# A change to a kernel

A Trainium2 kernel in raw Bass. Each change is traced through the code before it is run; then its result is given, and at the end why.

## The inputs

From the reference program:

~~~python
kernel_name = 'mk_hybrid_d1_jaxref_r4_ea9ce1'
~~~

The reference program's inputs, by name, type and shape:

~~~text
L0_attn_a_x: float32 [4, 1024, 512]
L0_attn_a_in_proj_w: float32 [2192, 512]
L0_attn_a_conv_w: float32 [1152, 4]
L0_attn_a_conv_b: float32 [1152]
L0_attn_a_dt_bias: float32 [16]
L0_attn_a_A_log: float32 [16]
L0_attn_a_D: float32 [16]
L0_attn_a_norm_w: float32 [1024]
L0_attn_a_out_proj_w: float32 [512, 1024]
L0_attn_b_in_proj_w: float32 [512, 2368]
L0_attn_b_conv_w: float32 [1280, 4]
L0_attn_b_conv_b: float32 [1280]
L0_attn_b_A_log: float32 [64]
L0_attn_b_D: float32 [64]
L0_attn_b_dt_bias: float32 [64]
L0_attn_b_norm_w: float32 [1024]
L0_attn_b_out_proj_w: float32 [1024, 512]
L0_ffn_in_gamma: float32 [512]
L0_ffn_in_beta: float32 [512]
L0_ffn_agg_w: float32 [512, 512]
L0_ffn_agg_b: float32 [512]
L0_ffn_pn_gamma: float32 [512]
L0_ffn_pn_beta: float32 [512]
L0_ffn_d1_w: float32 [512, 2048]
L0_ffn_d1_b: float32 [2048]
L0_ffn_d2_w: float32 [2048, 512]
L0_ffn_d2_b: float32 [512]
L0_ffn_bc_w: float32 [512, 512]
L0_ffn_bc_b: float32 [512]
L0_ffn_gate_w: float32 [512, 512]
L0_ffn_gate_b: float32 [512]
L0_ffn_out_gamma: float32 [512]
L0_ffn_out_beta: float32 [512]
~~~

## The kernel

This version passes the check below. Parts that the changes do not touch are left out, as marked.

~~~python
from contextlib import ExitStack
import concourse.bass as bass
from concourse import mybir
F32 = mybir.dt.float32
F32R = mybir.dt.float32r
BF16 = mybir.dt.bfloat16
ALU = mybir.AluOpType
ACT = mybir.ActivationFunctionType
P = 128
DM = 512
KD = DM // P
E = 1024
KE = E // P
BATCH, SEQ = 4, 1024
TOK = BATCH * SEQ
SUP = 256
# ... lines 17 to 22 left out
FREE = 2
# ... lines 24 to 50 left out
        self.tag, self.H, self.HP, self.N = tag, heads, head_dim, state
# ... lines 52 to 56 left out
        self.rows = P
# ... lines 58 to 69 left out
def arenas(nc, ctx):
    words = {"w": KD * (2 * E + 2 * P + 64), "cv": 10 * SUP, "pre": 10 * (HALO + SUP), "z": KE * SUP, "x": 4 * DM}
    return {k: ctx.enter_context(nc.sbuf_tensor(f"shared_{k}", [P, n], F32)) for k, n in words.items()}
# ... lines 73 to 111 left out
        self.x_loaded, self.var_ready, self.r0_ready, self.xn_ready = (
            signals(k) for k in ("x_loaded", "var_ready", "r0_ready", "xn_ready"))
# ... lines 114 to 129 left out
def build_constants(nc, ctx, ffn_w, mixers, weights, arena, mixer_signals, x_src):
    def sb(name, shape, dt=F32):
        return ctx.enter_context(nc.sbuf_tensor(name, shape, dt))
    c = {}
    c["ident"] = sb("ident", [P, P])
    c["tri_le"] = sb("tri_le", [P, P])
    c["tri_gt"] = sb("tri_gt", [P, P])
    c["ones"] = sb("ones", [P, P])
# ... lines 138 to 142 left out
    c["l_row"], c["s_row"] = sb("l_row", [P, 1]), sb("s_row", [P, 1])
# ... lines 144 to 158 left out
    with nc.Block() as block:
# ... lines 160 to 199 left out
        def _(dve):
            dve.wait_ge(made, c["steps"])
            nc.vector.tensor_reduce(c["of_head"][:], hd[:].rearrange("p o e c -> p (o e) c"), mybir.AxisListType.X, ALU.add).then_inc(built, 1)
            nc.vector.tensor_reduce(c["low_row"][:], low[:].rearrange("p a b -> p (a b)"), mybir.AxisListType.X, ALU.add
                                    ).then_inc(built, 1)
            nc.vector.tensor_reduce(c["l_row"][:], lrow[:].rearrange("p a b -> p (a b)"), mybir.AxisListType.X, ALU.add
                                    ).then_inc(built, 1)
            nc.vector.tensor_reduce(c["quad_row"][:], c["ident"][:].rearrange("p (q e) -> p e q", e=32)[:, 0:1, :],
                                    mybir.AxisListType.X, ALU.add).then_inc(built, 1)
            dve.wait_ge(built, 4)
            nc.vector.tensor_scalar(c["sign_row"][:], c["low_row"][:], -2.0, 1.0, ALU.mult, ALU.add).then_inc(built, 1)
            nc.vector.tensor_scalar(c["s_row"][:], c["l_row"][:], -1.0, 1.0, ALU.mult, ALU.add).then_inc(built, 1)
# ... lines 212 to 219 left out
def mixer_phase(nc, sig, before, cfg, c, arena, later, psum, x_src, x_dst, w):
    H, HP, N, NS = cfg.H, cfg.HP, cfg.N, cfg.slots
    NB = len(cfg.blocks)
    NSET, R, ND = cfg.sets, cfg.rows, cfg.copies
    FOLD = 2 * N == P
# ... lines 225 to 227 left out
    ident, tri_le, tri_gt, ones = c["ident"], c["tri_le"], c["tri_gt"], c["ones"]
# ... lines 229 to 231 left out
    with ctx:
        def sb(name, shape, dt=F32):
            return ctx.enter_context(nc.sbuf_tensor(f"{cfg.tag}_{name}", shape, dt))
        x_in, w_in = mixer_inputs(arena, cfg)
        w_out = sb("w_out", [P, KE, DM])
        conv_w, conv_b, norm_w, dt_bias, a_log, d_skip = (c["vectors"][cfg.tag][k] for k in (
# ... lines 238 to 246 left out
        cv = cut(arena["cv"], 0, NB, SUP)
        xs = sb("xs", [P, KE, SUP])
        bcs = sb("bcs", [P, 2, SUP])
        z_raw = cut(arena["z"], 0, KE, SUP)
        zs = sb("zs", [P, KE, SUP])
# ... lines 252 to 255 left out
        xt = sb("xt", [P, 2, E])
        bt = sb("bt", [P, 2, N])
        xdt = sb("xdt", [P, 2, H // 2, 48]) if PADDED else sb("xdt", [P, 2, H, HP])
        cs3 = sb("cs3", [P, 3, 2, H])
        e3 = sb("e3", [P, 3, 2, H])
        gt = sb("gt", [P, 2, P])
# ... lines 262 to 269 stand in the diff
        yz = sb("yz", [P, KE, P])
        sq = sb("sq", [P, KE, P])
        rs = sb("rs", [P, P])
        rv, rr, rt = sb("rv", [P, 1]), sb("rr", [P, 1]), sb("rt", [P, 1])
        kcol = sb("kcol", [P, 1])
        carrier = sb("carrier", [P, 1])
        work, seg, ybank = psum["work"], psum["seg"], psum["y"]
        xbc_loaded, z_loaded, out_loaded = sig("xbc_loaded"), sig("z_loaded"), sig("out_loaded")
        conv_scaled, w_out_ready = sig("conv_scaled"), sig("w_out_ready")
        setup_v = sig("setup_v")
# ... lines 280 to 287 left out
        xn_ready = sig("xn_ready")
        work_full = sig("work_full")
        xnT_ready = sig("xnT_ready")
        raw_ready = sig("raw_ready")
# ... lines 292 to 294 left out
        conv_done = sig("conv_done")
        halo_done = sig("halo_done")
        z_ready = sig("z_ready")
        silu_done = sig("silu_done")
        zs_done = sig("zs_done")
        xt_ready = sig("xt_ready")
        bt_ready = sig("bt_ready")
        aa_ready = sig("aa_ready")
        xdt_done = sig("xdt_done")
        cs3_ready = sig("cs3_ready")
        hilo_ready = sig("hilo_ready")
# ... lines 306 to 309 left out
        e3_ready = sig("e3_ready")
# ... lines 311 to 316 stand in the diff
        xw_ready = sig("xw_ready")
        dec_done = sig("dec_done")
        state_ready = sig("state_ready")
        seg_full = sig("seg_full")
        seg_taken = sig("seg_taken")
        exp_done = sig("exp_done")
        m_ready = sig("m_ready")
        ydiag_done = sig("ydiag_done")
        y1_added = sig("y1_added")
        yz_done = sig("yz_done")
# ... lines 327 to 334 left out
        fill0, fill1 = spread(["dt"] + blocks, NS), spread(["z1", "z2"], NS)
        if NP > 2:
            fill1 = [[], [], [], ["z1"], [], ["z2"]] + [[]] * (NS - 6)
        b_and_g = ["BG"] if FOLD else ["BT", "GT"]
# ... lines 339 to 344 stand in the diff
                    + ["ident0", "small1"])
        def schedule(prev, nxt):
            steps = head(prev, nxt)
            for p in range(NP):
                steps += fill0[2 * p] if nxt else []
                steps += [f"seg0.{p + 1}"] if p + 1 < NP else []
                steps += fill0[2 * p + 1] if nxt else []
                if p + 1 == NP:
# ... lines 353 to 366 stand in the diff
        def unit_bank(p, k):
# ... lines 368 to 370 left out
        Z_ORDER = ["z0a", "z0b", "z1", "z2", "zza", "zzb"]
        Z_BLOCKS = {"z0a": (0,), "z0b": (1,), "z1": (2, 3), "z2": (4, 5), "zza": (6,), "zzb": (7,)}
# ... lines 373 to 379 stand in the diff
                                            for a in ((False, True), (True, True), (True, False)))
        assert len(loop_uses) % 2 == 0
        assert first_uses[-2:] == loop_uses[-2:] == (["small0"] + state_steps(1))[-2:]
        class Section:
# ... lines 384 to 388 left out
            def bank(self, name):
# ... lines 390 to 409 left out
        def freed(eng, name, i, n):
            if name[:3] == "xnT":
                eng.wait_ge(xnT_ready, FREE + n * 2 + int(name[3]) + 1)
            elif name == "dt":
                eng.wait_ge(raw_ready, FREE + n + 1)
# ... lines 415 to 420 left out
            elif name[:2] == "xT":
                eng.wait_ge(xt_ready, FREE + i * 4 + int(name[2]) + 1)
# ... lines 423 to 431 left out
            elif name == "small0":
                eng.wait_ge(hilo_ready, FREE + n * 2 + 1)
            elif name == "small1":
                eng.wait_ge(hilo_ready, FREE + i * 2 + 2)
            elif name[:4] == "yoff":
                eng.wait_ge(y1_ready, FREE + i * 4 + 2 * int(name[4]) + "ab".index(name[5]) + 1)
            elif name[:5] == "state":
                eng.wait_ge(state_ready, FREE + i * 4 + 2 * int(name[5]) + (2 if FOLD else "ab".index(name[6]) + 1))
# ... lines 440 to 447 left out
        with nc.Block() as block:
# ... lines 449 to 505 left out
            def _(pe):
# ... lines 507 to 516 left out
                def use(name, sec):
# ... lines 518 to 524 left out
                    bank = sec.bank(name)
                    if name[:3] == "xnT":
                        j = int(name[3])
                        pe.wait_ge(xn_ready, FREE + 2 * n + j + 1)
# ... lines 529 to 543 left out
                    elif name[:2] == "xT":
                        j, half = divmod(int(name[2]), 2)
                        pe.wait_ge(silu_done, FREE + 2 * i + 1)
# ... lines 547 to 549 left out
                    elif name in ("BT", "BG"):
                        pe.wait_ge(silu_done, FREE + 2 * i + 2)
# ... lines 552 to 562 left out
                    elif name == "GT":
                        pe.wait_ge(silu_done, FREE + 2 * i + 2)
                        mm = b_times_c(bank)
                    elif name[:5] == "small":
# ... lines 567 to 569 left out
                        for k in range(NSET):
                            for d in range(ND):
                                mm = nc.tensor.matmul(bank[d * P // ND:(d + 1) * P // ND, k * P:(k + 1) * P],
                                                      aa[:, d, j, 4 * k:min(NS, 4 * k + 4)].rearrange(
                                                          "p g a e -> p (g a e)"), tri_le[:], start=True, stop=True)
# ... lines 575 to 586 stand in the diff
                        if FOLD:
                            for q in range(2):
                                mm = nc.tensor.matmul(bank[q * N:(q + 1) * N, :], bt[:, j, :],
# ... lines 590 to 594 left out
                    elif name in ("rs0", "prs"):
                        pe.wait_ge(sq_done, FREE + 2 * (2 * i + (name == "rs0")))
# ... lines 597 to 600 left out
                    elif name in ("rt0", "prt"):
                        pe.wait_ge(rs_ready, FREE + 2 * i + (name == "rt0"))
                        mm = nc.tensor.matmul(bank[:, 0:1], rs[:], c["quad_row"][:], start=True, stop=True)
                    else:
                        pe.wait_ge(yz_done, FREE + 2 * (2 * i + (name == "out0")))
                        if isinstance(i, int) and i == 0:
                            pe.wait_ge(w_out_ready, 1)
                        for k in range(KE):
                            mm = nc.tensor.matmul(bank[:, :], yz[:, k, :], w_out[:, k, :],
                                                  start=(k == 0), stop=(k == KE - 1))
                    mm.then_inc(work_full, 1)
                def seg_unit(tile, p):
# ... lines 613 to 618 stand in the diff
                                              rhs[p // 2][r:r + 32, 4 * half:4 * half + 4, :].rearrange("p h l -> p (h l)"),
                                              start=True, stop=True)
                        if k % 2 == 1:
                            mm.then_inc(seg_full, 1)
                def ydiag_slot(tile, j, s):
                    pe.wait_ge(m_ready, FREE + tile * NS + s + 1)
# ... lines 625 to 632 left out
                    else:
                        for b in range(4):
                            for q in range(2):
                                mm = nc.tensor.matmul(ybank[64 * q:64 * q + 64, (4 * s + b) * P:(4 * s + b + 1) * P],
                                                      xdt[:, j, 8 * s + 2 * b + q, :],
# ... lines 638 to 643 stand in the diff
                    if not cfg.gate_first:
                        pe.wait_ge(sq_done, FREE + 2 * tile)
                    for b in range(KE):
                        mm = nc.tensor.matmul(ybank[:, b * P:(b + 1) * P], y1[:, b * P:(b + 1) * P], ident[:],
                                              start=(b % 4 == 0), stop=False, is_transpose=True,
                                              skip_group_check=True)
                    mm.then_inc(y1_added, 1)
                def run(sec, steps):
                    for name in steps:
                        if is_use(name):
# ... lines 654 to 659 stand in the diff
                            if kind[:3] == "seg":
                                seg_unit(2 * sec.i + j, int(s))
                            else:
                                if s == "0":
# ... lines 664 to 669 stand in the diff
                pe.wait_ge(z_loaded, 16)
                run(prologue(), pro_steps[-6:])
# ... lines 672 to 677 left out
                pe.wait_ge(exp_done, FREE + 2 * NSUP * NS)
                keep_running(nc, seg[0], ident, 10)
            @block.scalar
            def _(act):
                steps = Steps()
                def link(ins):
                    ins.then_inc(a_chain, 1)
                    act.wait_ge(a_chain, steps.next())
                def xnT_copy(sec, j):
                    act.wait_ge(work_full, sec.full(f"xnT{j}"))
                    nc.scalar.copy(xnT[:, :, j * P:(j + 1) * P],
                                   sec.bank(f"xnT{j}")[:, :].rearrange("p (k t) -> p k t", k=KD)
                                   ).then_inc(xnT_ready, 1)
# ... lines 691 to 694 left out
                def block_copy(sec, b):
                    m = cfg.blocks[b][1]
                    act.wait_ge(work_full, sec.full(f"blk{b}"))
                    if b == 0:
                        act.wait_ge(halo_done, FREE + sec.n)
                    bank = sec.bank(f"blk{b}")
# ... lines 701 to 703 left out
                def z_copy(sec, name):
                    got = Z_BLOCKS[name]
                    act.wait_ge(work_full, sec.full(name))
                    nc.scalar.copy(z_raw[:, got[0]:got[-1] + 1, :],
                                   sec.bank(name)[:, 0:len(got) * SUP].rearrange("p (b t) -> p b t", t=SUP)
                                   ).then_inc(z_ready, 1)
                def silus(sec):
# ... lines 711 to 718 stand in the diff
                    else:
                        nc.scalar.activation(bcs[:], cv[:, KE:NB, :], ACT.Silu).then_inc(silu_done, 1)
                def gate_silu(i):
                    act.wait_ge(yz_done, FREE + 4 * i)
                    act.wait_ge(z_ready, FREE + 6 * i + 6)
                    nc.scalar.activation(zs[:], z_raw[:], ACT.Silu, scale=cfg.gate_scale
                                         ).then_inc(zs_done, 1)
                    nc.scalar.preload_act_table_set(EXP_LN_TABLE)
                def xt_copy(sec, k):
# ... lines 728 to 734 stand in the diff
                def bt_copy(sec):
                    act.wait_ge(work_full, sec.full(b_and_g[0]))
                    act.wait_ge(state_ready, FREE + 4 * sec.i)
                    nc.scalar.copy(bt[:].rearrange("p j n -> p (j n)"), sec.bank(b_and_g[0])[:, 0:2 * N]
                                   ).then_inc(bt_ready, 1)
# ... lines 740 to 747 stand in the diff
                    act.wait_ge(ydiag_done, FREE + 2 + tile * NS + s - 3)
                    nc.scalar.activation(decay[:, slot_buffer(j, s)].rearrange("p h l -> p (h l)"),
                                         seg[s % 2][:, :], ACT.Relu, scale=-1.0).then_inc(seg_taken, 1)
                def slot_exp(sec, j, s):
                    tile = 2 * sec.i + j
                    act.wait_ge(seg_taken, FREE + tile * NS + s + 1)
                    d = decay[:, slot_buffer(j, s)].rearrange("p h l -> p (h l)")
                    nc.scalar.activation(d, d, ACT.Exp, scale=-1.0).then_inc(exp_done, 1)
                def square(tile):
                    for half in range(2):
                        cols = slice(half * 4, half * 4 + 4)
                        act.wait_ge(yz_done, FREE + 2 * tile + half + 1)
# ... lines 760 to 763 left out
                        nc.scalar.activation(sq[:, cols, :], src, ACT.Square).then_inc(sq_done, 1)
                def out_rsqrt(tile):
                    act.wait_ge(rv_ready, FREE + tile + 1)
                    act.wait_ge(out_done, FREE + tile)
                    link(nc.scalar.activation(rr[:], rv[:], ACT.Ln))
                    nc.scalar.activation(rr[:], rr[:], ACT.Exp, scale=-0.5).then_inc(r1_ready, 1)
# ... lines 770 to 777 left out
                def supertile(sec, prev, nxt):
# ... lines 779 to 782 left out
                    bt_copy(sec)
                    if prev:
# ... lines 785 to 799 stand in the diff
                        if nxt:
                            fills(sec, fill0[2 * p])
# ... lines 802 to 811 left out
                    if nxt:
# ... lines 813 to 823 stand in the diff
                        if p + 1 < NP:
# ... lines 825 to 833 left out
                for s in (xnT_ready, tap_ready, z_ready, silu_done, xt_ready, bt_ready, seg_taken, exp_done, sq_done,
                          e3_ready):
                    act.sem_inc(s, FREE)
# ... lines 837 to 840 left out
                act.wait_ge(setup_v, 1)
                nc.scalar.activation(a_low[:], a_low[:], ACT.Exp)
                nc.scalar.activation(a_high[:], a_high[:], ACT.Exp).then_inc(setup_a, 1)
# ... lines 844 to 864 left out
            def _(dve):
                steps = Steps()
                def link(ins):
                    ins.then_inc(v_chain, 1)
                    dve.wait_ge(v_chain, steps.next())
                def norm_stats(n):
# ... lines 871 to 876 left out
                    nc.vector.tensor_scalar(ln_v[:], mv[:, :, 1], LN_EPS, None, ALU.add).then_inc(var_ready, 1)
# ... lines 878 to 936 left out
                def make_xdt(sec, j):
# ... lines 938 to 941 left out
                    dve.wait_ge(xt_ready, FREE + 4 * i + 2 * j + 2)
                    if PADDED:
# ... lines 944 to 949 left out
                        ins.then_inc(xdt_done, 1)
                    else:
                        nc.vector.tensor_tensor(xdt[:, j], xt[:, j, :].rearrange("p (h q) -> p h q", h=H),
                                                dt[:, j, :].unsqueeze(2).to_broadcast([P, H, HP]), ALU.mult
                                                ).then_inc(xdt_done, 1)
# ... lines 955 to 959 left out
                def masked_gt(sec):
                    dve.wait_ge(work_full, sec.full(b_and_g[-1]))
                    if FOLD:
                        dve.wait_ge(bt_ready, FREE + sec.i + 1)
                    dve.wait_ge(m_ready, FREE + 2 * sec.i * NS)
# ... lines 965 to 967 left out
                def small_sums(sec, j):
# ... lines 969 to 972 left out
                    nc.vector.scalar_tensor_tensor(out=flat[1], in0=sums_of, scalar=c["low_row"][0:R],
                                                   in1=flat[0].bitcast(F32), op0=ALU.mult, op1=ALU.add
                                                   ).then_inc(hilo_ready, 1)
                def exponent_sides(tile):
                    flat = [t[0:R].rearrange("p k l -> p (k l)") for t in (parts, l_side)]
                    dve.wait_ge(hilo_ready, FREE + tile + 1)
                    dve.wait_ge(exp_done, FREE + tile * NS)
                    nc.vector.tensor_scalar(flat[1], flat[0], c["l_row"][0:R], c["s_row"][0:R], ALU.mult, ALU.add
                                            ).then_inc(l_side_ready, 1)
                    nc.vector.tensor_scalar(lhs[0:R, 0:NSET, :].rearrange("p k l -> p (k l)"), flat[0],
                                            c["s_row"][0:R], c["l_row"][0:R], ALU.mult, ALU.add).then_inc(lhs_ready, 1)
# ... lines 984 to 987 left out
                def from_state(sec, j):
                    tile = 2 * sec.i + j
                    for q in range(2):
                        name = f"yoff{j}" + "ab"[q]
                        dve.wait_ge(work_full, sec.full(name))
                        if q == 0:
                            if j == 0:
                                dve.wait_ge(kept, FREE + sec.i + 1)
                            dve.wait_ge(e3_ready, FREE + sec.i + 1)
                            dve.wait_ge(y1_added, FREE + tile)
                        hh = H // 2
                        nc.vector.tensor_tensor(y1[:, q * 512:(q + 1) * 512].rearrange("p (h q) -> p h q", h=hh),
# ... lines 1000 to 1005 stand in the diff
                    if s == 0 and j == 0:
                        dve.wait_ge(gt_ready, sec.i + 1)
                    d = decay[:, slot_buffer(j, s)]
                    nc.vector.tensor_tensor(d, d, gt[:, j].unsqueeze(1).to_broadcast([P, 8, P]), ALU.mult
                                            ).then_inc(m_ready, 1)
                def state_add(sec, j):
                    tile = 2 * sec.i + j
                    dve.wait_ge(dec_done, FREE + tile + 1)
                    if FOLD:
                        dve.wait_ge(work_full, sec.full(f"state{j}"))
                        nc.vector.tensor_tensor(state[:], state[:], sec.bank(f"state{j}")[:, :], ALU.add
                                                ).then_inc(state_ready, 2)
                        return
                    for q in range(2):
                        name = f"state{j}" + "ab"[q]
                        dve.wait_ge(work_full, sec.full(name))
                        half = state[0:N, q * 512:(q + 1) * 512]
                        nc.vector.tensor_tensor(half, half, sec.bank(name)[0:N, :], ALU.add
                                                ).then_inc(state_ready, 1)
                def gate(sec, j):
# ... lines 1026 to 1031 stand in the diff
                        nc.vector.tensor_tensor(yz[:, cols, :],
                                                ybank[:, half * 512:(half + 1) * 512].rearrange("p (b t) -> p b t", b=4),
                                                zs[:, cols, j * P:(j + 1) * P], ALU.mult).then_inc(yz_done, 1)
                def square_sums(sec, name):
                    dve.wait_ge(work_full, sec.full(name))
                    nc.vector.tensor_copy(rs[:], sec.bank(name)[:, 0:P]).then_inc(rs_ready, 1)
                def rms_var(sec, name):
                    dve.wait_ge(work_full, sec.full(name))
                    nc.vector.tensor_scalar(rv[:], sec.bank(name)[:, 0:1], 1.0 / E, cfg.eps, ALU.mult, ALU.add
                                            ).then_inc(rv_ready, 1)
                def out_scale(tile):
                    dve.wait_ge(r1_ready, tile + 1)
                    newton_rsqrt_column(nc, link, rr[:], rv[:], rt[:])
                def out_add(sec, name, i, j):
                    dve.wait_ge(res_loaded[j], 16 * i + 16)
                    dve.wait_ge(work_full, sec.full(name))
                    nc.vector.scalar_tensor_tensor(out=x_res[:, j, :], in0=sec.bank(name)[:, :], scalar=rr[:],
                                                   in1=x_res[:, j, :], op0=ALU.mult, op1=ALU.add
                                                   ).then_inc(out_done, 1)
# ... lines 1051 to 1056 left out
                def supertile(sec, prev, nxt):
                    i = sec.i
                    masked_gt(sec)
# ... lines 1060 to 1074 stand in the diff
                        norm_into_w_out()
                    for p in range(NP):
                        for g in (2 * p, 2 * p + 1):
                            if nxt and "dt" in fill0[g]:
# ... lines 1079 to 1089 left out
                            elif g % 2 == 0:
                                exponent_sides(2 * i + 1)
                    if NP == 1:
# ... lines 1093 to 1104 stand in the diff
                        keep_column(sec)
                    for p in range(NP):
# ... lines 1107 to 1115 left out
                        small_sums(sec, 0)
                    state_add(sec, 1)
# ... lines 1118 to 1130 stand in the diff
                if cfg.conv_scale != 1.0:
                    nc.vector.tensor_scalar(conv_w[:], conv_w[:], cfg.conv_scale, None, ALU.mult).then_inc(conv_scaled, 1)
                else:
                    dve.sem_inc(conv_scaled, 1)
# ... lines 1135 to 1138 left out
                dve.sem_inc(y1_added, FREE)
# ... lines 1140 to 1167 left out
            def _(pool):
# ... lines 1169 to 1176 left out
                def tile_steps(i, j, ln=None):
# ... lines 1178 to 1181 left out
                    if j == 0:
                        pool.wait_ge(kcol_ready, i + 1)
# ... lines 1184 to 1187 left out
                        if FOLD:
                            pool.wait_ge(dec_done, FREE + tile)
                            for q in range(2):
                                rows, heads = slice(q * N, (q + 1) * N), slice(q * H // 2, (q + 1) * H // 2)
                                one = ones[rows, 0:H].rearrange("p (j h) -> p j h", j=2)
# ... lines 1193 to 1206 stand in the diff
                        xw4 = xw[:].rearrange("p (h o q) -> p h o q", o=2, q=HP)
                        e4 = e3[:, 1, j, :].rearrange("p (h o) -> p h o", o=2)
# ... lines 1209 to 1212 left out
                    else:
                        nc.gpsimd.tensor_tensor(xw[:].rearrange("p (h q) -> p h q", h=H), xdt[:, j],
# ... lines 1215 to 1220 stand in the diff
                                            decays.unsqueeze(2).to_broadcast([P, H // 2 if FOLD else H, HP]), ALU.mult
                                            ).then_inc(dec_done, 1)
                    if ln is not None:
                        norm_rsqrt(ln)
                for s in (skip_done, y1x_ready, dec_done, kept, xw_ready, folded):
# ... lines 1226 to 1231 stand in the diff
                    tile_steps(r + 1, 0)
                    tile_steps(r + 1, 1, ln=r + 3)
# ... lines 1234 to 1236 left out
def ffn_phase(nc, sig, before, tag, c, arena, following, psum, x_src, x_dst, w):
# ... lines 1238 to 1243 left out
    GT = NT * P
    GROUPS = TOK // GT
    AHEAD = 3
# ... lines 1247 to 1252 left out
    ident = c["ident"]
# ... lines 1254 to 1256 left out
    with ctx:
        def sb(name, shape, dt=F32):
            return ctx.enter_context(nc.sbuf_tensor(f"{tag}_{name}", shape, dt))
# ... lines 1260 to 1267 left out
        own = [(sb(f"x1T{k}", [P, KD, GT]), sb(f"gate{k}", [P, KD, GT])) for k in range(AHEAD)]
# ... lines 1269 to 1288 left out
        seg, ybank, work = psum["seg"], psum["y"], psum["work"]
# ... lines 1290 to 1314 left out
        gate_full, gate_taken, raw_ready = sig("gate_full"), sig("gate_taken"), sig("raw_ready")
# ... lines 1316 to 1318 left out
        with nc.Block() as block:
# ... lines 1320 to 1704 left out
            def _(pool):
# ... lines 1706 to 1723 left out
                def out_scale(n):
                    pool.wait_ge(stats2_ready, n + 1)
                    if n >= 1:
                        pool.wait_ge(done, NT * n)
                    link(nc.gpsimd.tensor_scalar(v_out[:], mv2[:, :, 1], EPS, None, ALU.add))
                    nc.gpsimd.tensor_tensor(r_out[:], v_out[:], root[:], ALU.pow).then_inc(r_out_ready, 1)
# ... lines 1730 to 1753 left out
def build(nc, out, **a):
# ... lines 1755 to 1763 left out
    with ExitStack() as ctx:
        psum = {
            "work": [ctx.enter_context(nc.psum_tensor(f"work{k}", [P, 512], F32)) for k in range(2)],
            "seg": [ctx.enter_context(nc.psum_tensor(f"seg{k}", [P, 1024], F32)) for k in range(2)],
            "y": ctx.enter_context(nc.psum_tensor("y", [P, 1024], F32)),
# ... lines 1769 to 1803 left out
~~~

## The check

Each version is built for the chip and then run in the instruction-level simulator with its race detector on. The run must end, and the outputs must be finite and agree with the reference within bounds. A version can fail by a data race, a semaphore race, a deadlock, NaN or inf, wrong values, a read of memory that it has not written, or a refusal by the build. The simulator fills memory that was never written with NaN and refuses most reads of bytes that still belong to an earlier tile.

## Change 1, to the kernel above

~~~diff
--- before.py
+++ after.py
@@ -262,8 +262,12 @@
         hi = sb("hi", [P, NSET, P], F32R)
         parts, l_side = sb("parts", [P, NSET, P]), sb("l_side", [P, NSET, P])
         decay = sb("decay", [P, DECAYS, 8, P])
-        y1 = sb("y1", [P, E])
-        skip = sb("skip", [P, E])
+        if FOLD:
+            cc, cdec, xd = sb("cc", [P, SUP]), sb("cdec", [P, 8, P]), sb("xd", [P, KE, P])
+            l_ones, d_chan = sb("l_ones", [P, P], F32R), sb("d_chan", [P, KE])
+        else:
+            y1 = sb("y1", [P, E])
+            skip = sb("skip", [P, E])
         xw = sb("xw", [P, E])
         state = sb("state", [P, E // 2]) if FOLD else sb("state", [P, E])
         e_fold = sb("e_fold", [P, 2, H // 2]) if FOLD else None
@@ -311,6 +315,8 @@
         kcol_ready = sig("kcol_ready")
         kept = sig("kept")
         folded = sig("folded")
+        cs_full, cs_exp_done, cdec_ready = sig("cs_full"), sig("cs_exp_done"), sig("cdec_ready")
+        yoff_done, y_taken = sig("yoff_done"), sig("y_taken")
         y1_ready = sig("y1_ready")
         skip_done = sig("skip_done")
         y1x_ready = sig("y1x_ready")
@@ -339,6 +345,10 @@
         def state_steps(j):
             return [f"state{j}"] if FOLD else [f"state{j}a", f"state{j}b"]
         def head(prev, nxt):
+            if FOLD:
+                return (["zza", "xT0", "xT1", "xT2", "xT3"] + b_and_g + ["csum0"] + (["prs"] if prev else []) + ["zzb"]
+                        + (["prt"] if prev else []) + (["xnT0"] if nxt else []) + (["pout"] if prev else [])
+                        + (["xnT1"] if nxt else []) + ["seg0.0", "yoff0", "small1"])
             return (["zza", "xT0", "xT1", "xT2", "xT3"] + b_and_g + ["zzb"]
                     + (["prs"] if prev else []) + ["yoff0a", "yoff0b", "seg0.0"] + (["prt"] if prev else [])
                     + (["xnT0"] if nxt else []) + (["pout"] if prev else []) + (["xnT1"] if nxt else [])
@@ -353,14 +363,15 @@
                     steps += state_steps(0)
                 steps += [f"ydiag0.{2 * p}", f"ydiag0.{2 * p + 1}"]
             steps += ["z0a", "z0b"] if nxt else []
-            steps += ["rs0", "yoff1a", "yoff1b", "seg1.0", "rt0", "out0"]
+            steps += ["rs0", "csum1", "rt0", "out0", "seg1.0", "yoff1"] if FOLD else \
+                ["rs0", "yoff1a", "yoff1b", "seg1.0", "rt0", "out0"]
             for p in range(NP):
                 steps += fill1[2 * p] if nxt else []
                 steps += [f"seg1.{p + 1}"] if p + 1 < NP else (["sums"] if nxt else [])
                 steps += fill1[2 * p + 1] if nxt else []
                 if p + 1 == NP:
                     steps += (["small0"] if nxt else []) + state_steps(1)
-                if p == 0:
+                if p == 0 and not FOLD:
                     steps += ["ident1"]
                 steps += [f"ydiag1.{2 * p}", f"ydiag1.{2 * p + 1}"]
             return steps
@@ -373,7 +384,7 @@
         def slot_buffer(j, s):
             return (j * NS + s) % DECAYS
         def is_use(step):
-            return not step.startswith(("seg", "ydiag", "ident"))
+            return not step.startswith(("seg", "ydiag", "ident", "csum") + (("yoff",) if FOLD else ()))
         pro_steps = ["xnT0", "xnT1", "dt"] + blocks + ["z0a", "z0b", "z1", "z2", "sums", "small0"]
         epi_steps = ["prs", "prt", "pout"]
         first_uses, loop_uses, last_uses = ([s for s in schedule(*a) if is_use(s)]
@@ -575,12 +586,8 @@
                     elif name[:4] == "yoff":
                         j, q = int(name[4]), "ab".index(name[5])
                         pe.wait_ge(state_ready, FREE + 2 * (2 * i + j))
-                        if FOLD:
-                            c_half = bcs[N:P, 0, j * P:(j + 1) * P] if q else bcs[0:N, 1, j * P:(j + 1) * P]
-                            mm = nc.tensor.matmul(bank[:, :], c_half, state[q * N:(q + 1) * N, :], start=True, stop=True)
-                        else:
-                            mm = nc.tensor.matmul(bank[:, :], bcs[0:N, 1, j * P:(j + 1) * P],
-                                                  state[0:N, q * 512:(q + 1) * 512], start=True, stop=True)
+                        mm = nc.tensor.matmul(bank[:, :], bcs[0:N, 1, j * P:(j + 1) * P],
+                                              state[0:N, q * 512:(q + 1) * 512], start=True, stop=True)
                     elif name[:5] == "state":
                         j = int(name[5])
                         pe.wait_ge(xw_ready, FREE + 2 * i + j + 1)
@@ -613,6 +620,8 @@
                     pe.wait_ge(lhs_ready, tile + 1)
                     pe.wait_ge(rhs_ready[p // 2], tile + 1)
                     pe.wait_ge(seg_taken, FREE + tile * NS + 2 * p)
+                    if FOLD:
+                        pe.wait_ge(cs_exp_done, tile + 1)
                     for k in range(4):
                         slot, half, r = unit_bank(p, k)
                         mm = nc.tensor.matmul(seg[k // 2][:, (k % 2) * 512:(k % 2 + 1) * 512], lhs[r:r + 32, p // 2, :],
@@ -638,6 +647,28 @@
                                                       decay[:, slot_buffer(j, s), 4 * q + b, :],
                                                       start=False, stop=True, skip_group_check=True)
                     mm.then_inc(ydiag_done, 1)
+                def row_sums(tile):
+                    pe.wait_ge(rhs_ready[0], tile + 1)
+                    pe.wait_ge(seg_taken, FREE + tile * NS)
+                    for half in range(2):
+                        rows = slice(half * 64, half * 64 + 64)
+                        mm = nc.tensor.matmul(seg[0][:, half * 512:(half + 1) * 512], l_ones[rows, :],
+                                              rhs[0][rows, 4 * half:4 * half + 4, :].rearrange("p h l -> p (h l)"),
+                                              start=True, stop=True)
+                    mm.then_inc(cs_full, 1)
+                def from_state_channels(tile):
+                    pe.wait_ge(setup_v, 1)
+                    pe.wait_ge(cdec_ready, FREE + tile + 1)
+                    pe.wait_ge(state_ready, FREE + 2 * tile)
+                    pe.wait_ge(y_taken, FREE + 2 * tile)
+                    for b in range(4):
+                        for s in range(2):
+                            for q in range(2):
+                                mm = nc.tensor.matmul(ybank[64 * q:64 * q + 64, (4 * s + b) * P:(4 * s + b + 1) * P],
+                                                      state[s * N:(s + 1) * N, (2 * b + q) * HP:(2 * b + q + 1) * HP],
+                                                      cdec[s * N:(s + 1) * N, 4 * q + b, :],
+                                                      start=(b == 0), stop=False, skip_group_check=True)
+                    mm.then_inc(yoff_done, 1)
                 def ident_add(tile):
                     pe.wait_ge(y1x_ready, FREE + tile + 1)
                     pe.wait_ge(yz_done, FREE + 2 * tile)
@@ -654,6 +685,10 @@
                             use(name, sec)
                         elif name[:5] == "ident":
                             ident_add(2 * sec.i + int(name[5]))
+                        elif name[:4] == "csum":
+                            row_sums(2 * sec.i + int(name[4]))
+                        elif name[:4] == "yoff":
+                            from_state_channels(2 * sec.i + int(name[4]))
                         else:
                             kind, s = name.split(".")
                             j = int(kind[-1])
@@ -664,6 +699,7 @@
                                     pe.wait_ge(xdt_done, FREE + 2 * sec.i + j + 1)
                                 ydiag_slot(2 * sec.i + j, j, int(s))
                 pe.sem_inc(ydiag_done, FREE + 2)
+                pe.sem_inc(yoff_done, FREE)
                 run(prologue(), pro_steps[:2])
                 pe.wait_ge(xbc_loaded, 16)
                 run(prologue(), pro_steps[2:-6])
@@ -711,8 +747,15 @@
                     n = sec.n
                     act.wait_ge(conv_done, FREE + (n + 1) * NB)
                     act.wait_ge(xt_ready, FREE + 4 * n)
+                    if FOLD:
+                        act.wait_ge(skip_done, FREE + 2 * n)
                     nc.scalar.activation(xs[:], cv[:, 0:KE, :], ACT.Silu).then_inc(silu_done, 1)
-                    act.wait_ge(y1_ready, FREE + 4 * n)
+                    if FOLD:
+                        act.wait_ge(cdec_ready, FREE + 2 * n)
+                        for q in range(2):
+                            nc.scalar.activation(cc[q * N:(q + 1) * N, :], cv[N:P, KE, :], ACT.Silu)
+                    else:
+                        act.wait_ge(y1_ready, FREE + 4 * n)
                     if FOLD:
                         nc.scalar.activation(bcs[:, 0, :], cv[:, KE, :], ACT.Silu)
                         nc.scalar.activation(bcs[0:N, 1, :], cv[N:P, KE, :], ACT.Silu).then_inc(silu_done, 1)
@@ -728,7 +771,8 @@
                     j, half = divmod(k, 2)
                     act.wait_ge(work_full, sec.full(f"xT{k}"))
                     if k == 0:
-                        act.wait_ge(skip_done, FREE + 2 * sec.i)
+                        if not FOLD:
+                            act.wait_ge(skip_done, FREE + 2 * sec.i)
                         act.wait_ge(xdt_done, FREE + 2 * sec.i)
                     nc.scalar.copy(xt[:, j, half * 512:(half + 1) * 512], sec.bank(f"xT{k}")[:, :]
                                    ).then_inc(xt_ready, 1)
@@ -740,8 +784,14 @@
                 def sums_exp(i):
                     act.wait_ge(cs3_ready, i + 1)
                     act.wait_ge(dec_done, FREE + 2 * i)
-                    act.wait_ge(y1_ready, FREE + 4 * i)
+                    if not FOLD:
+                        act.wait_ge(y1_ready, FREE + 4 * i)
                     nc.scalar.activation(e3[:], cs3[:], ACT.Exp).then_inc(e3_ready, 1)
+                def row_decay(tile):
+                    act.wait_ge(cs_full, tile + 1)
+                    act.wait_ge(yoff_done, FREE + tile)
+                    nc.scalar.activation(cdec[:].rearrange("p h l -> p (h l)"), seg[0][:, :], ACT.Exp
+                                         ).then_inc(cs_exp_done, 1)
                 def slot_bound(sec, j, s):
                     tile = 2 * sec.i + j
                     act.wait_ge(seg_full, tile * NS + s + 1)
@@ -785,15 +835,22 @@
                         square(2 * i - 1)
                     z_copy(sec, "zzb")
                     gate_silu(i)
+                    if FOLD:
+                        row_decay(2 * i)
+                        if prev:
+                            out_rsqrt(2 * i - 1)
+                        if nxt:
+                            xnT_copy(sec, 0)
+                            xnT_copy(sec, 1)
                     slot_bound(sec, 0, 0)
                     slot_bound(sec, 0, 1)
                     slot_exp(sec, 0, 0)
-                    if prev:
+                    if prev and not FOLD:
                         out_rsqrt(2 * i - 1)
-                    if nxt:
+                    if nxt and not FOLD:
                         xnT_copy(sec, 0)
                     slot_exp(sec, 0, 1)
-                    if nxt:
+                    if nxt and not FOLD:
                         xnT_copy(sec, 1)
                     for p in range(NP):
                         behind = fill0[2 * p + 1] if nxt else []
@@ -813,11 +870,15 @@
                         z_copy(sec, "z0a")
                     if nxt:
                         z_copy(sec, "z0b")
+                    if FOLD:
+                        row_decay(2 * i + 1)
+                        out_rsqrt(2 * i)
                     slot_bound(sec, 1, 0)
                     slot_bound(sec, 1, 1)
                     slot_exp(sec, 1, 0)
                     slot_exp(sec, 1, 1)
-                    out_rsqrt(2 * i)
+                    if not FOLD:
+                        out_rsqrt(2 * i)
                     for p in range(NP):
                         if nxt:
                             fills(sec, fill1[2 * p])
@@ -1000,6 +1061,16 @@
                                                 sec.bank(name)[:, :].rearrange("p (h q) -> p h q", h=hh),
                                                 e3[:, 0, j, q * hh:(q + 1) * hh].unsqueeze(2).to_broadcast([P, hh, HP]),
                                                 ALU.mult).then_inc(y1_ready, 1)
+                def decay_c(sec, j):
+                    tile = 2 * sec.i + j
+                    dve.wait_ge(cs_exp_done, tile + 1)
+                    c8 = cc[:, j * P:(j + 1) * P].unsqueeze(1).to_broadcast([P, 8, P])
+                    if j == 0:
+                        dve.wait_ge(kcol_ready, sec.i + 1)
+                        nc.vector.scalar_tensor_tensor(out=cdec[:], in0=cdec[:], scalar=kcol[:], in1=c8, op0=ALU.mult,
+                                                       op1=ALU.mult).then_inc(cdec_ready, 1)
+                    else:
+                        nc.vector.tensor_tensor(cdec[:], cdec[:], c8, ALU.mult).then_inc(cdec_ready, 1)
                 def slot_mult(sec, j, s):
                     tile = 2 * sec.i + j
                     dve.wait_ge(exp_done, FREE + tile * NS + s + 1)
@@ -1026,6 +1097,20 @@
                     tile = 2 * sec.i + j
                     dve.wait_ge(zs_done, sec.i + 1)
                     dve.wait_ge(sq_done, FREE + 2 * tile)
+                    if FOLD:
+                        dve.wait_ge(skip_done, FREE + tile + 1)
+                        for half in range(2):
+                            dve.wait_ge(ydiag_done, FREE + 2 + tile * NS + (half + 1) * (NS // 2))
+                            cols = slice(half * 4, half * 4 + 4)
+                            nc.vector.tensor_tensor(
+                                yz[:, cols, :], ybank[:, half * 512:(half + 1) * 512].rearrange("p (b t) -> p b t", b=4),
+                                xd[:, cols, :], ALU.add).then_inc(y_taken, 1)
+                        for half in range(2):
+                            dve.wait_ge(y_taken, FREE + 2 * tile + half + 1)
+                            cols = slice(half * 4, half * 4 + 4)
+                            nc.vector.tensor_tensor(yz[:, cols, :], yz[:, cols, :], zs[:, cols, j * P:(j + 1) * P], ALU.mult
+                                                    ).then_inc(yz_done, 1)
+                        return
                     for half in range(2):
                         dve.wait_ge(ydiag_done, FREE + 2 + tile * NS + (half + 1) * (NS // 2))
                         cols = slice(half * 4, half * 4 + 4)
@@ -1060,15 +1145,22 @@
                     make_xdt(sec, 0)
                     if prev:
                         square_sums(sec, "prs")
-                    from_state(sec, 0)
+                    if not FOLD:
+                        from_state(sec, 0)
                     if prev:
                         rms_var(sec, "prt")
                     make_xdt(sec, 1)
+                    if FOLD:
+                        if prev:
+                            out_scale(2 * i - 1)
+                        decay_c(sec, 0)
+                        if prev:
+                            out_add(sec, "pout", i - 1, 1)
                     slot_mult(sec, 0, 0)
-                    if prev:
+                    if prev and not FOLD:
                         out_scale(2 * i - 1)
                     slot_mult(sec, 0, 1)
-                    if prev:
+                    if prev and not FOLD:
                         out_add(sec, "pout", i - 1, 1)
                     small_sums(sec, 1)
                     if not prev:
@@ -1093,12 +1185,19 @@
                         state_add(sec, 0)
                         gate(sec, 0)
                     square_sums(sec, "rs0")
-                    from_state(sec, 1)
-                    rms_var(sec, "rt0")
+                    if FOLD:
+                        rms_var(sec, "rt0")
+                        out_scale(2 * i)
+                        decay_c(sec, 1)
+                        out_add(sec, "out0", i, 0)
+                    else:
+                        from_state(sec, 1)
+                        rms_var(sec, "rt0")
                     slot_mult(sec, 1, 0)
                     slot_mult(sec, 1, 1)
-                    out_scale(2 * i)
-                    out_add(sec, "out0", i, 0)
+                    if not FOLD:
+                        out_scale(2 * i)
+                        out_add(sec, "out0", i, 0)
                     if nxt:
                         halo(sec)
                         next_decays(sec)
@@ -1118,13 +1217,21 @@
                     gate(sec, 1)
                     if nxt:
                         exponent_sides(2 * sec.n)
-                for s in (xn_ready, raw_ready, conv_done, halo_done, xdt_done, hilo_ready, y1_ready, state_ready,
+                for s in (cdec_ready, y_taken, xn_ready, raw_ready, conv_done, halo_done, xdt_done, hilo_ready, y1_ready, state_ready,
                           yz_done, out_done, rs_ready, rv_ready, m_ready):
                     dve.sem_inc(s, FREE)
                 sec = prologue()
                 nc.vector.memset(aa[:], 0.0)
                 nc.vector.memset(pre[:, :, 0:HALO], 0.0)
                 dve.wait_ge(small_loaded, 16 * 5)
+                if FOLD:
+                    nc.vector.tensor_scalar(l_ones[:], ones[:], c["l_row"][:], None, ALU.mult)
+                    for r in range(0, P, 32):
+                        other = slice(N, P) if r % 64 == 0 else slice(0, N)
+                        nc.vector.tensor_scalar(l_ones[r:r + 32, other], ones[r:r + 32, other], 0.0, None, ALU.mult)
+                    for q in range(2):
+                        nc.vector.tensor_copy(d_chan[q * N:(q + 1) * N, :], d_skip[q * N:(q + 1) * N, :].rearrange(
+                            "p (b q) -> p b q", q=2)[:, :, q])
                 link(nc.vector.tensor_scalar(a_low[:], a_log[:], 44.0, None, ALU.min))
                 link(nc.vector.tensor_tensor(a_high[:], a_log[:], a_low[:], ALU.subtract))
                 nc.vector.tensor_scalar(a_high[:], a_high[:], 80.0, None, ALU.min).then_inc(setup_v, 1)
@@ -1193,14 +1300,21 @@
                                 ins = nc.gpsimd.tensor_tensor(e_fold[rows], e3[rows, 2, :, heads], one, ALU.mult)
                             ins.then_inc(folded, 1)
                             pool.wait_ge(folded, FREE + i + 1)
-                    pool.wait_ge(xt_ready, FREE + 4 * i + 2 * j + 2)
-                    nc.gpsimd.tensor_tensor(skip[:].rearrange("p (h q) -> p h q", h=H),
-                                            xt[:, j, :].rearrange("p (h q) -> p h q", h=H),
-                                            d_skip[:].unsqueeze(2).to_broadcast([P, H, HP]), ALU.mult
-                                            ).then_inc(skip_done, 1)
-                    pool.wait_ge(y1_ready, FREE + 2 * tile + 2)
-                    pool.wait_ge(skip_done, FREE + tile + 1)
-                    nc.gpsimd.tensor_tensor(y1[:], y1[:], skip[:], ALU.add).then_inc(y1x_ready, 1)
+                    if FOLD:
+                        pool.wait_ge(silu_done, FREE + 2 * i + 1)
+                        pool.wait_ge(y_taken, FREE + 2 * tile)
+                        nc.gpsimd.tensor_tensor(xd[:], xs[:, :, j * P:(j + 1) * P],
+                                                d_chan[:].unsqueeze(2).to_broadcast([P, KE, P]), ALU.mult
+                                                ).then_inc(skip_done, 1)
+                    else:
+                        pool.wait_ge(xt_ready, FREE + 4 * i + 2 * j + 2)
+                        nc.gpsimd.tensor_tensor(skip[:].rearrange("p (h q) -> p h q", h=H),
+                                                xt[:, j, :].rearrange("p (h q) -> p h q", h=H),
+                                                d_skip[:].unsqueeze(2).to_broadcast([P, H, HP]), ALU.mult
+                                                ).then_inc(skip_done, 1)
+                        pool.wait_ge(y1_ready, FREE + 2 * tile + 2)
+                        pool.wait_ge(skip_done, FREE + tile + 1)
+                        nc.gpsimd.tensor_tensor(y1[:], y1[:], skip[:], ALU.add).then_inc(y1x_ready, 1)
                     pool.wait_ge(xdt_done, FREE + tile + 1)
                     pool.wait_ge(state_ready, FREE + 2 * tile)
                     if PADDED:
@@ -1215,6 +1329,8 @@
                                                 e3[:, 1, j, :].unsqueeze(2).to_broadcast([P, H, HP]), ALU.mult
                                                 ).then_inc(xw_ready, 1)
                     pool.wait_ge(xw_ready, FREE + tile + 1)
+                    if FOLD:
+                        pool.wait_ge(yoff_done, FREE + tile + 1)
                     by_head = state[:].rearrange("p (h q) -> p h q", q=HP)
                     decays = e_fold[:, j, :] if FOLD else e3[:, 2, j, :]
                     nc.gpsimd.tensor_tensor(by_head, by_head,
@@ -1226,6 +1342,7 @@
                     pool.sem_inc(s, FREE)
                 norm_rsqrt(1)
                 pool.wait_ge(small_loaded, 16 * 5)
+                pool.wait_ge(setup_v, 1)
                 tile_steps(0, 0)
                 tile_steps(0, 1, ln=2)
                 with pool.Fori(0, NSUP - 3) as r:
~~~

### Trace

1. The hunks, in diff order.
 - Buffers: under `FOLD`, `y1` and `skip` go; `cc`, `cdec`, `xd`, `l_ones` (F32R) and `d_chan` arrive.
 - Signals: `cs_full`, `cs_exp_done`, `cdec_ready`, `yoff_done`, `y_taken`.
 - Schedule: the FOLD head and middle get `csum`/`yoff` steps, lose `ident`, and reorder `prs` and `zzb`. `is_use` excludes the new steps.
 - PE: `yoff` loses its FOLD arm in `use`; `seg_unit` waits `cs_exp_done`; `row_sums` writes `seg[0]`; `from_state_channels` writes `ybank`.
 - ACT: `silus` writes `cc`; `row_decay` reads `seg[0]` into `cdec`; `out_rsqrt` and `xnT_copy` move.
 - DVE: `decay_c`, a two-pass `gate`, `l_ones`/`d_chan` setup, moved `out_scale`/`out_add`.
 - Pool: `xd` from `xs`, plus waits on `y_taken`, `yoff_done` and `setup_v`.

2. Space. `y1` and `skip` free 4096+4096 = 8192 bytes per partition. The new buffers take 1024 (`cc`) + 4096 (`cdec`) + 4096 (`xd`) + 512 (`l_ones`) + 32 (`d_chan`) = 9760. Growth is 1568 bytes, and the total cannot be formed. The semaphore total is also in left-out lines.

3. Work bank parity. The FOLD loop loses four uses (`yoff0a`, `yoff0b`, `yoff1a`, `yoff1b`), so `len(loop_uses) % 2 == 0` keeps its parity. Closed.

4. Do the channels match? With two slots, `ybank` block 4s+b, half q, is head 8s+2b+q. `state[s*N:(s+1)*N, (2b+q)*HP:...]` is local head 2b+q of fold s. `cdec[s*N.., 4*q+b]` uses the slot order that `ydiag` reads in `decay[..., 4*q+b, :]`. The shapes are K=64, M=64, N=128. They agree.

5. Does `row_sums` give cs for the right fold? `l_ones` keeps rows 0-31 and 64-95 for columns 0-63, and rows 32-63 and 96-127 for columns 64-127. `half` takes 64 rows into one bank of `seg[0]`. This needs `unit_bank` to give r = 64*half + 32*slot; that body is left out. The l rows of `rhs` carry the sums (`l_side = parts*l_row + s_row`), so dropping the s rows leaves cs itself, and Exp gives its decay. This is consistent with `seg`, where `lhs` has 1 on the l rows.

6. Are the PSUM bits right? For b=0, `start=True` hits (s=0,q=0), (0,1), (1,0), (1,1). The Trainium skill (PSUM page) says a first matmul clears the 2 KiB bank on the quadrants written. Bank s and the two quadrants of q are distinct in each of the four, so none clears another. For b=1..3 the columns have clear bits and are overwritten. `ydiag` then adds with `start=False`. Do row tiles collide? Fold s=0 (rows 0-63) writes only bank 0 and s=1 only bank 1; the two halves of `row_sums` also use different banks. Closed.

7. Reuse of `seg[0]`. `row_sums` for tile t waits `seg_taken >= FREE + 2t`, so both slots of t-1 were read. `seg_unit` waits `cs_exp_done >= t+1` before overwriting. ACT reads after `cs_full >= t+1`. Closed for the first, middle and last tiles.

8. `cdec`. ACT writes after `yoff_done >= FREE+t`, DVE multiplies after `cs_exp_done >= t+1`, and PE reads after `cdec_ready >= FREE+t+1`. For t=0, `pe.sem_inc(yoff_done, FREE)` opens it. `cc` is rewritten after `cdec_ready >= FREE+2n`, and its first read follows ACT's later `row_decay`, whose queue is FIFO. Closed.

9. `state`. Pool decays it after `yoff_done >= FREE+tile+1`; PE reads it after `state_ready >= FREE+2*tile`, with 2 increments per tile. Closed.

10. Sequence reset. `kept` used to zero `e3[:,0]` for tile 0 of a supertile. Now `scalar=kcol[:]` after `kcol_ready >= i+1` does so for j=0, and j=1 had no such wait before. That `kcol` holds the same value in every partition rests on left-out lines.

11. `ybank` and `xd`. The first gate pass reads bank 0 after `ydiag_done` FREE+2+2t+1 and bank 1 after FREE+2+2t+2; each slot writes its own bank. PE restarts the bank after `y_taken >= FREE+2t`. Pool rewrites `xd` after the same count. The second pass waits `y_taken >= FREE+2t+half+1`, which covers the read-after-write on DVE. Only one operand is PSUM. If the FOLD mixer were not `gate_first`, `square` would matter here; its source lines and the configuration are left out.

12. `yz` overwritten while PE reads it for `out`? `out_add` of tile t-1 (`pout` or `out0`) stands before `gate` of t on DVE and waits `work_full`. ACT's squares are covered by `sq_done >= FREE+2t`. Closed.

13. `xs` has a new reader, Pool. `silus(n)` waits `skip_done >= FREE+2n`. Pool's `xd` for tile 2i+1 waits for `gate(2i)`, which needs `xd(2i)`, `zs_done` and `ydiag`, none of them from `silus(n)`. `d_chan` is written before the `setup_v` increment, for which Pool waits. `l_ones` precedes on DVE the `l_side_ready` from which `rhs` is built; its full write and partial rewrites are ordered writes on the same engine, with no read between. `d_chan[q half, b]` = `d_skip` head 2b+q, which is right.

14. Deadlock in the head.
 - PE: BG, csum0, prs, zzb, prt, xnT0, pout, xnT1, seg0.0, yoff0, small1.
 - ACT: bt_copy, square, zzb, gate_silu, row_decay, out_rsqrt, xnT0, xnT1, slot_bound.
 - DVE: masked_gt, xdt0, prs, prt, xdt1, out_scale, decay_c, out_add, slot_mult.
 `prt` needs the bank of `prs`, freed by DVE without ACT's `row_decay`. `out_rsqrt` needs `rv_ready`, which DVE gives before `out_scale`. xnT1 reuses the bank of xnT0, which ACT frees before it needs xnT1. `small1` reuses the bank of `pout`, freed by `out_add`, which follows `decay_c` on DVE and waits for `pout` itself and `res_loaded`. No cycle.

15. Deadlock in the middle. PE rs0, csum1, rt0, out0, seg1.0, yoff1; ACT row_decay, out_rsqrt, slots; DVE rs0, rt0, out_scale, decay_c, out_add, slot_mult. `out_rsqrt(2i)` needs `out_done >= FREE+2i`, met by the earlier `pout`. `rhs` for 2i+1 follows `exp_done` of tile 2i. Pool's `dec` of 2i+1 waits yoff1, which needs nothing from it. No cycle.

16. Removed waits. `sums_exp` drops `y1_ready`; `e3` now has only Pool readers among the printed lines, covered by `dec_done`. `xt_copy` drops `skip_done`; the skip no longer reads `xt`, and `xdt_done` remains. `bcs` is guarded by `cdec_ready`, which follows `masked_gt`'s wait on BG. Closed.

17. Weighing. No fault appears in the printed lines. The riskiest new access is the `ybank` start in `from_state_channels`, closed by `pe.wait_ge(y_taken, FREE + 2 * tile)` and by the separate bank per s. The remaining risk lies in `unit_bank`, `gate_first`, `kcol` and the space and semaphore totals. The forecast is that the version passes.

Verdict before the run: it passes the check (chance of passing: 77 in 100).

### Result

The version failed with a data race.

~~~text
RaceCondition: Single-core race (core 0)
WRITE(a_l_ones) without proper synchronization with prior op WRITE(a_l_ones) which is DVE instruction #16, but this WRITE is only synchronized with DVE instructions through #13.
Prior Instruction I-2265 : DVE TensorScalarPtr wait:S[vectors_loaded_a]>=80 out=[dt.float32r@a_l_ones_set:[[128, 128], [1, 128]]] in=[dt.float32@ones_set:[[128, 128], [1, 128]], dt.float32@l_row_set:[[1, 128], [1, 1]]] op0=AluOpType.mult reverse0=False op1=AluOpType.bypass reverse1=False apply_transpose=False is_tensor_scalar_addr=False is_scalar_tensor_tensor=False is_tensor_tensor_scan=False negate_second_output=False 
Current Instruction I-2266 : DVE TensorScalarPtr out=[dt.float32r@a_l_ones_set+64:[[128, 32], [1, 64]]] in=[dt.float32@ones_set+64:[[128, 32], [1, 64]], 0] op0=AluOpType.mult reverse0=False op1=AluOpType.bypass reverse1=False apply_transpose=False is_tensor_scalar_addr=False is_scalar_tensor_tensor=False is_tensor_tensor_scan=False negate_second_output=False 
~~~

## Trying a fix

The message names two DVE writes to `a_l_ones`. The prior one, I-2265, DVE instruction #16, writes `[[128, 128], [1, 128]]`: the full `l_ones[:]`. The current one, I-2266, writes 32 partitions by 64 columns at offset 64: the r=0 rewrite of `l_ones[r:r + 32, other]`. The current write is synchronized only through #13. The change's setup first fills `l_ones[:]`, then zeroes `other` in four row groups, with neither an increment nor a wait between. Queue order on DVE is not completion, so each rewrite overlaps an unfinished write. A repair must order the writes or make them disjoint. Disjoint halves need no count on `v_chain`, whose `Steps` lines are left out. The paired writes to `d_chan` and `cc` are already disjoint, and `gate` waits between its passes.

~~~diff
--- before.py
+++ after.py
@@ -1226,7 +1226,8 @@
                 dve.wait_ge(small_loaded, 16 * 5)
                 if FOLD:
-                    nc.vector.tensor_scalar(l_ones[:], ones[:], c["l_row"][:], None, ALU.mult)
                     for r in range(0, P, 32):
-                        other = slice(N, P) if r % 64 == 0 else slice(0, N)
+                        own, other = (slice(0, N), slice(N, P)) if r % 64 == 0 else (slice(N, P), slice(0, N))
+                        nc.vector.tensor_scalar(l_ones[r:r + 32, own], ones[r:r + 32, own], c["l_row"][r:r + 32], None,
+                                                ALU.mult)
                         nc.vector.tensor_scalar(l_ones[r:r + 32, other], ones[r:r + 32, other], 0.0, None, ALU.mult)
                     for q in range(2):
~~~

Each of the four row groups writes its `own` and `other` 64 columns once, so the eight writes cover all of `l_ones` without overlap and give the same values. The later `setup_v` and `l_side_ready` increments still follow them on DVE. No buffer, semaphore or count changes. The run stopped during setup, so a fault in the loop may still show; the printed waits on `cdec`, `seg[0]`, `ybank` and `yz` hold, which leaves the left-out lines as the main risk. Chance of passing: 80 in 100.

The patched version passed the check.

The run confirms that disjoint writes clear the reported pair and that no second fault shows; it was not on a chip. The patch cures the fault and gives up nothing of the change, at three more DVE setup instructions. The cause's "each rewrite overlaps an unfinished write" says too much: the message shows only that the second write was not synchronized with the first. The printed lines show no other place to mend.

## Why change 1 failed

For this checker, two overlapping writes that both stand in DVE's queue need a wait that covers the first, or an explicit drain, between them. The rule comes from the message: program order on DVE does not count as synchronization. Before the change `l_ones` did not exist, so no lines needed protecting.

Whether a chip would be harmed is unclear. The Trainium skill (VectorE page) gives measurements of stale same-engine reads after writes, which is another hazard than two overlapping writes.

The trace in hindsight. Step 13 went wrong. It saw the pair and closed it with "ordered writes on the same engine, with no read between". That assumed that DVE program order settles a write after a write, and it considered only whether a read came between.

The printed code shows the convention. `link` is defined on DVE as `ins.then_inc(v_chain, 1)` followed by `dve.wait_ge(v_chain, steps.next())`. The constants block puts `dve.wait_ge(built, 4)` before the next DVE instructions read its results. The changed `gate` waits on `y_taken` between its two DVE passes over `yz`. Comparing the rectangles of the `l_ones` writes gives 32 rows by 64 columns shared at r = 0, and the same at r = 32, 64 and 96.

Step 17's "No fault appears in the printed lines" was false too, since both writes to `l_ones` are printed; it placed the risk in `ybank` and in left-out lines. The recounted sums hold: 9760 bytes added, 8192 freed, 1568 growth. Step 3's four removed uses are also right.

To carry over. When a change writes a buffer on DVE and later writes it again there, in whole or in part, intersect the rectangles of the two writes and, if they overlap, look between them for a semaphore wait that covers the first write, or an explicit drain; this checker does not accept DVE program order for an overlapping write.
